# A change to a kernel

A Trainium2 kernel in Tile for eight cores. Each change is traced through the code before it is run; then its result is given, and at the end why.

## The inputs

From the reference program:

~~~python
kernel_name = 'mk_prb_d2_jaxref_r4_8b3d3a'
~~~

The reference program's inputs, by name, type and shape, before any split over the cores:

~~~text
L0_attn_x: bfloat16 [8, 1024, 256]
L0_attn_Wq: bfloat16 [256, 256]
L0_attn_Wk: bfloat16 [256, 256]
L0_attn_Wv: bfloat16 [256, 256]
L0_attn_Wo: bfloat16 [256, 256]
L0_ffn_W_gate: bfloat16 [256, 8]
L0_ffn_b_gate: bfloat16 [8]
L0_ffn_W1: bfloat16 [8, 256, 256]
L0_ffn_b1: bfloat16 [8, 256]
L0_ffn_W2: bfloat16 [8, 256, 256]
L0_ffn_b2: bfloat16 [8, 256]
L1_attn_Wq: bfloat16 [256, 256]
L1_attn_Wk: bfloat16 [256, 256]
L1_attn_Wv: bfloat16 [256, 256]
L1_attn_Wo: bfloat16 [256, 256]
L1_attn_bo: bfloat16 [256]
L1_ffn_We: bfloat16 [8, 256, 256]
L1_ffn_be: bfloat16 [8, 256]
L1_ffn_Wg: bfloat16 [256, 8]
L1_ffn_bg: bfloat16 [8]
~~~

## The kernel

This version passes the check below.

~~~python
from concourse import mybir, bass
AF = mybir.ActivationFunctionType
ALU = mybir.AluOpType
bf = mybir.dt.bfloat16
f32 = mybir.dt.float32
u32 = mybir.dt.uint32
NO_SYNC = mybir.DependencyInfo(mybir.DependencyClass.NoSync, mybir.DependencyReason.DATA)
def input_shard_spec():
    return {"L0_attn_x": (("core_a", "core_b", "hbm"), None, None)}
class K:
    def __init__(self, tc, ins, out):
        self.tc, self.nc, self.ins, self.out = tc, tc.nc, ins, out
    def consts(self):
        nc, cp = self.nc, self.cp
        ident = self.ident = cp.tile([128, 128], bf, name="ident")
        nc.gpsimd.memset(ident[:], 1.0)
        nc.gpsimd.affine_select(ident[:], ident[:], pattern=[[-1, 128]], compare_op=ALU.is_equal, fill=0.0, base=0, channel_multiplier=1)
        par = cp.tile([128, 4], f32, name="par")
        self.even = cp.tile([128, 1], f32, name="even")
        self.odd = cp.tile([128, 1], f32, name="odd")
        nc.gpsimd.memset(par[:], 1.0)
        nc.gpsimd.affine_select(par[:], par[:], pattern=[[-32, 4]], compare_op=ALU.is_ge, fill=0.0, base=0, channel_multiplier=1)
        nc.gpsimd.affine_select(par[:], par[:], pattern=[[32, 4]], compare_op=ALU.is_ge, fill=0.0, base=15, channel_multiplier=-1)
        nc.vector.reduce_sum(self.even[:], par[:], axis=mybir.AxisListType.X)
        nc.vector.tensor_scalar(self.odd[:], self.even[:], -1.0, 1.0, op0=ALU.mult, op1=ALU.add)
        self.mhalf = cp.tile([128, 4], f32, name="mhalf")
        nc.gpsimd.memset(self.mhalf[:], -0.5)
        self.iota = cp.tile([128, 8], f32, name="iota")
        self.V = []
        for l in range(2):
            v = cp.tile([128, 8, 16, 17], bf, name=f"V{l}")
            self.V.append(v)
        nc.gpsimd.memset(self.V[0][:, :, :, 16:17], 1.0)
        self.wpad = []
        for l in range(2):
            w = cp.tile([128, 4, 128], bf, name=f"wpad{l}")
            self.wpad.append(w)
    def load(self):
        nc, cp, ins = self.nc, self.cp, self.ins
        self.x = []
        xv = ins["L0_attn_x"][0].rearrange("(i p) d -> p i d", p=128)
        for g in range(2):
            self.x.append(cp.tile([128, 4, 256], bf, name=f"x{g}"))
        stage = self.stp.tile([128, 32, 256], bf, name="stage")
        self.raw = {}
        def attn_w(l, i, n, eng):
            t = stage[:, 8 * l + 2 * i:8 * l + 2 * i + 2, :]
            eng.dma_start(out=t, in_=ins[f"L{l}_attn_{n}"][:, :].rearrange("(a p) m -> p a m", p=128))
            self.raw[n, l] = t
        nc.sync.dma_start(out=self.x[0][:, 0:2, :], in_=xv[:, 0:2, :])
        nc.scalar.dma_start(out=self.x[0][:, 2:4, :], in_=xv[:, 2:4, :])
        attn_w(0, 0, "Wq", nc.sync)
        attn_w(0, 1, "Wk", nc.scalar)
        attn_w(0, 2, "Wv", nc.sync)
        nc.scalar.dma_start(out=self.x[1][:], in_=xv[:, 4:8, :])
        self.Wg, self.bg = [], []
        self.brow = []
        for l in range(2):
            self.Wg.append(cp.tile([128, 2, 8], bf, name=f"Wg{l}"))
            self.bg.append(cp.tile([128, 8], bf, name=f"bg{l}"))
            self.brow.append(cp.tile([128, 256], bf, name=f"brow{l}"))
        self.b1 = cp.tile([128, 8, 2], bf, name="b1")
        self.b2 = cp.tile([8, 256], bf, name="b2")
        self.W1 = cp.tile([128, 8, 2, 256], bf, name="W1")
        self.W2 = cp.tile([128, 8, 2, 256], bf, name="W2")
        self.We = cp.tile([128, 8, 2, 256], bf, name="We")
        self.bpad = stage[:, 16:24, :].rearrange("p e (a c) -> p e a c", c=128)
        def gate_w(l, wn, bn):
            nc.sync.dma_start(out=self.Wg[l][:], in_=ins[wn][:, :].rearrange("(a p) e -> p a e", p=128))
            nc.sync.dma_start(out=self.bg[l][:], in_=ins[bn][:].partition_broadcast(128))
        def big(t, n):
            v = ins[n][:, :, :].rearrange("e (a p) h -> p e a h", p=128)
            for q in range(4):
                nc.sync.dma_start(out=t[:, 2 * q:2 * q + 2], in_=v[:, 2 * q:2 * q + 2])
        gate_w(0, "L0_ffn_W_gate", "L0_ffn_b_gate")
        big(self.W1, "L0_ffn_W1")
        nc.sync.dma_start(out=self.b1[:], in_=ins["L0_ffn_b1"][:, :].rearrange("e (a p) -> p e a", p=128))
        nc.sync.dma_start(out=self.b2[:], in_=ins["L0_ffn_b2"][:, :])
        attn_w(0, 3, "Wo", nc.sync)
        big(self.W2, "L0_ffn_W2")
        for i, n in enumerate(("Wq", "Wk", "Wv", "Wo")):
            attn_w(1, i, n, nc.sync)
        gate_w(1, "L1_ffn_Wg", "L1_ffn_bg")
        big(self.We, "L1_ffn_We")
    def late_consts(self):
        nc = self.nc
        for l in range(2):
            nc.gpsimd.memset(self.wpad[l][:], 0.0)
            nc.gpsimd.memset(self.wpad[l][:, :, 8:9], 1.0)
            nc.gpsimd.memset(self.brow[l][:], 0.0)
        nc.sync.dma_start(out=self.brow[1][0:8, :], in_=self.ins["L1_ffn_be"][:, :])
        nc.sync.dma_start(out=self.brow[1][8:9, :], in_=self.ins["L1_attn_bo"][:].unsqueeze(0))
        for e in range(8):
            nc.gpsimd.memset(self.iota[:, e:e + 1], float(e))
        nc.gpsimd.memset(self.V[1][:, :, :, 16:17], 1.0)
        nc.gpsimd.memset(self.bpad, 0.0)
        for e in range(8):
            nc.gpsimd.tensor_copy(self.bpad[:, e, :, e:e + 1], self.b1[:, e, :].unsqueeze(2))
        yield 0.0
    def gtile(self, shape, dt, name):
        return self.gp.tile(shape, dt, name=name, tag="g")
    def transpose_weights(self, l, names, evac):
        nc = self.nc
        for n in names:
            raw = self.raw[n, l]
            ps = self.gtile([128, 2, 256], bf, "wT_ps")
            for mb in range(2):
                for nb in range(2):
                    nc.tensor.transpose(ps[:, mb, nb * 128:(nb + 1) * 128], raw[:, nb, mb * 128:(mb + 1) * 128], self.ident[:])
            t = self.cp.tile([128, 2, 256], bf, name=f"{n}T{l}")
            evac(t[:], ps[:])
            self.WT[n, l] = t
            yield 0.4
    def bias_prep(self):
        nc = self.nc
        while self.slot < 8:
            yield None
        bp = self.bpad
        self.nb1 = self.cp.tile([128, 8, 2], f32, name="nb1")
        nc.vector.tensor_scalar(self.nb1[:], self.b1[:], -1.0, None, op0=ALU.mult)
        ps = self.gtile([128, 256], f32, "b2ps")
        for e in range(8):
            for hb in range(2):
                nc.tensor.matmul(ps[:], bp[:, e, hb, :], self.W2[:, e, hb, :], start=(e + hb == 0), stop=(e == 7 and hb == 1))
        nc.vector.tensor_tensor(self.brow[0][0:8, :], ps[0:8, :], self.b2[:], op=ALU.add)
        yield 0.9
    def ln_proj(self, l, h):
        nc = self.nc
        g, o = h // 2, 2 * (h % 2)
        first = l == 0 and h == 0
        while l == 1 and h not in self.fdone:
            yield None
        src = self.x[g] if l == 0 else self.r[0, g]
        st = self.sp.tile([128, 2, 6], f32, name="st")
        mv = self.sp.tile([128, 2, 2], f32, name="mv")
        ve = self.sp.tile([128, 2], f32, name="ve")
        rs = self.sp.tile([128, 2], f32, name="rs")
        xn = self.wp.tile([128, 2, 256], bf, name="xn")
        for i in range(2):
            nc.vector.bn_stats(st[:, i, :], src[:, o + i, :])
            nc.vector.bn_aggr(mv[:, i, :], st[:, i, :])
        nc.vector.tensor_scalar(ve[:], mv[:, :, 1], 1e-5, None, op0=ALU.add)
        nc.gpsimd.tensor_tensor(rs[:], ve[:], self.mhalf[:, 0:2], op=ALU.pow)
        for i in range(2):
            nc.vector.tensor_scalar(xn[:, i, :], src[:, o + i, :], mv[:, i, 0:1], rs[:, i:i + 1], op0=ALU.subtract, op1=ALU.mult)
        yield 0.1
        yield from self.after(2)
        ps = self.gtile([128, 2, 256], bf, "xT_ps")
        for i in range(2):
            for c in range(2):
                nc.tensor.transpose(ps[:, c, i * 128:(i + 1) * 128], xn[:, i, c * 128:(c + 1) * 128], self.ident[:])
        if h % 2 == 0:
            self.xT[l, g] = self.xp.tile([128, 2, 512], bf, name="xT")
        xT = self.xT[l, g][:, :, o * 128:(o + 2) * 128]
        nc.vector.tensor_copy(xT, ps[:])
        yield 0.3
        yield from self.after(1)
        for f in range(2):
            fs = slice(f * 128, (f + 1) * 128)
            pqk = self.gtile([128, 2, 256], f32, "pqk")
            for j, n in enumerate(("Wq", "Wk")):
                for mb in range(2):
                    nc.tensor.matmul(pqk[:, j, :], self.WT[n, l][:, mb, fs], xT[:, mb, :], start=(mb == 0), stop=(mb == 1))
            q = self.qp.tile([128, 2, 256], bf, name="q")
            k = self.kp.tile([128, 256], bf, name="k")
            nc.vector.tensor_scalar(q[:, 0, :], pqk[:, 0, :], self.even[:], None, op0=ALU.mult)
            if first:
                nc.scalar.activation(q[:, 1, :], pqk[:, 0, :], AF.Copy, scale=self.odd[:])
            else:
                nc.vector.tensor_scalar(q[:, 1, :], pqk[:, 0, :], self.odd[:], None, op0=ALU.mult)
            nc.vector.tensor_copy(k[:], pqk[:, 1, :])
            self.Q[l, h, f], self.Kt[l, h, f] = q, k
            yield 0.53
        pv = self.gtile([128, 2, 256], f32, "pv")
        for j in range(2):
            for mb in range(2):
                nc.tensor.matmul(pv[:, j, :], xT[:, mb, j * 128:(j + 1) * 128], self.WT["Wv", l][:, mb, :], start=(mb == 0), stop=(mb == 1))
        nc.vector.tensor_copy(self.V[l][:, 2 * h:2 * h + 2, :, 0:16], pv[:].rearrange("p j (h d) -> p j h d", d=16))
        self.Vdone.add((l, h))
        yield 0.53
    def scores(self, slot):
        nc = self.nc
        l, h, f, kb = slot
        q0 = 128 if kb == 2 * h + 1 else 0
        S = [self.Sp.tile([128, 2, 512], f32, name="S")[:, :, 0:2 * (256 - q0)] for _ in range(2)]
        K, Q = self.Kt[l, kb // 2, f], self.Q[l, h, f]
        for r in (2, 3, 0, 1):
            rr = slice(32 * r, 32 * r + 32)
            nc.tensor.matmul(S[r // 2][:, r % 2, :], K[rr, (kb % 2) * 128:(kb % 2 + 1) * 128], Q[rr, :, q0:256],
                             start=True, stop=True, tile_position=(32 * r, 0))
        return S
    def exps(self, slot, S):
        nc = self.nc
        l, h, f, kb = slot
        w = 128 if kb == 2 * h + 1 else 256
        P = []
        for s in range(2):
            p = self.pp.tile([128, 2, 2, w], bf, name="P", tag="P")
            nc.scalar.activation(p[:].rearrange("p r a q -> p r (a q)"), S[s], AF.Exp, scale=0.25)
            if kb >= 2 * h:
                ap = p[:, :, :, 0:128]
                nc.gpsimd.affine_select(ap, ap, pattern=[[0, 2], [0, 2], [1, 128]], compare_op=ALU.is_ge, fill=0.0, base=0, channel_multiplier=-1)
            P.append(p)
        return P
    def pv(self, l, h, f, Ps):
        nc = self.nc
        O = self.gtile([128, 2, 8, 17], f32, "O")
        first, n = True, 0
        for kb in range(2 * h + 2):
            while len(Ps) < min(kb + 2, 2 * h + 2):
                yield None
            P = Ps[kb]
            last = kb == 2 * h + 1
            for qi in ((1,) if last else (0, 1)):
                for hh in range(8):
                    r, par = hh // 2, hh % 2
                    col = 0 if last else 128 * qi
                    nc.tensor.matmul(O[:, qi, hh, :], P[r // 2][:, r % 2, par, col:col + 128], self.V[l][:, kb, 8 * f + hh, :],
                                     start=first, stop=(kb == 2 * h + qi), skip_group_check=True)
                    first = False
            if kb % 4 == 3 or last:
                yield 0.4 * (kb % 4) + 0.2
        la = self.lall[:, l, h, f]
        rl = self.sp.tile([128, 2, 8], f32, name="rl")
        if f == 0:
            self.osb[l, h] = self.op.tile([128, 2, 256], bf, name="osb")
        nc.vector.tensor_scalar(la, O[:, :, :, 16], 1e-12, None, op0=ALU.max)
        nc.vector.reciprocal(rl[:], la)
        nc.vector.tensor_tensor(self.osb[l, h][:, :, f * 128:(f + 1) * 128].rearrange("p q (h d) -> p q h d", d=16),
                                O[:, :, :, 0:16], rl[:].unsqueeze(3).to_broadcast([128, 2, 8, 16]), op=ALU.mult)
    def attention(self):
        slots = [(l, h, f, kb) for l in range(2) for h in range(4) for f in range(2) for kb in range(2 * h + 2)]
        Ps = {}
        self.need(lambda: slots[0][:3] in self.Q)
        S = self.scores(slots[0])
        for n, slot in enumerate(slots):
            self.slot = n
            l, h, f, kb = slot
            u = slot[:3]
            Ps.setdefault(u, []).append(self.exps(slot, S))
            if n + 1 < len(slots):
                nx = slots[n + 1]
                self.need(lambda: nx[:3] in self.Q)
                S = self.scores(nx)
            if kb == (0 if u == slots[-1][:3] else 2 * h + 1):
                self.pvq.append((u, self.pv(*u, Ps[u])))
            self.fill(1.65 if n < 46 else 1.25)
        self.slot += 1
        while self.pvq:
            self.pump()
    def gate(self, l, g):
        nc = self.nc
        while (l, 2 * g + 1) not in self.Vdone:
            yield None
        xT = self.xT[l, g]
        ps = self.gtile([128, 4, 8], f32, "lg_ps")
        for i in range(4):
            for mb in range(2):
                nc.tensor.matmul(ps[:, i, :], xT[:, mb, i * 128:(i + 1) * 128], self.Wg[l][:, mb, :], start=(mb == 0), stop=(mb == 1))
        lg = self.sp.tile([128, 4, 8], f32, name="lg")
        nc.vector.tensor_tensor(lg[:], ps[:], self.bg[l][:].unsqueeze(1).to_broadcast([128, 4, 8]), op=ALU.add)
        mx = self.sp.tile([128, 4, 8], f32, name="mx")
        ix = self.sp.tile([128, 4, 8], u32, name="ix")
        for i in range(4):
            nc.vector.max(mx[:, i, :], lg[:, i, :])
            nc.vector.max_index(ix[:, i, :], mx[:, i, :], lg[:, i, :])
        yield 0.25
        ixf = self.sp.tile([128, 4, 2], f32, name="ixf")
        nc.vector.tensor_copy(ixf[:], ix[:, :, 0:2])
        if l == 0:
            gv = mx
        else:
            gv = self.sp.tile([128, 4, 2], f32, name="gv")
            d = self.sp.tile([128, 4], f32, name="d")
            ed = self.sp.tile([128, 4], f32, name="ed")
            nc.vector.tensor_tensor(d[:], mx[:, :, 1], mx[:, :, 0], op=ALU.subtract)
            nc.scalar.activation(ed[:], d[:], AF.Exp)
            nc.vector.tensor_scalar(d[:], ed[:], 1.0, None, op0=ALU.add)
            nc.vector.reciprocal(gv[:, :, 0], d[:])
            nc.vector.tensor_tensor(gv[:, :, 1], gv[:, :, 0], ed[:], op=ALU.mult)
        oh = self.sp.tile([128, 4, 2, 8], f32, name="oh")
        nc.vector.tensor_tensor(oh[:], self.iota[:].unsqueeze(1).unsqueeze(1).to_broadcast([128, 4, 2, 8]),
                                ixf[:].unsqueeze(3).to_broadcast([128, 4, 2, 8]), op=ALU.is_equal)
        nc.vector.tensor_tensor(oh[:], oh[:], gv[:, :, 0:2].unsqueeze(3).to_broadcast([128, 4, 2, 8]), op=ALU.mult)
        wpad = self.wpad[l]
        nc.vector.tensor_tensor(wpad[:, :, 0:8], oh[:, :, 0, :], oh[:, :, 1, :], op=ALU.add)
        yield 0.1
        yield from self.after(2)
        pt = self.gtile([128, 4, 128], bf, "wT2_ps")
        for i in range(4):
            nc.tensor.transpose(pt[:, i, :], wpad[:, i, :], self.ident[:])
        wT = self.wp.tile([128, 512], bf, name="wT")
        nc.vector.tensor_copy(wT[:], pt[:].rearrange("p i t -> p (i t)"))
        dr = self.drp.tile([8, 512], bf, name=f"wd{l}{g}")
        nc.sync.dma_start(out=dr[:, :], in_=wT[0:8, :])
        wbc = self.bp.tile([128, 8, 512], bf, name="wbc")
        nc.sync.dma_start(out=wbc[:], in_=dr[:, :].partition_broadcast(128))
        self.wT[l, g], self.wbc[l, g], self.gslot[l, g] = wT, wbc, self.slot
        yield 0.3
    def moe(self, l, g):
        nc = self.nc
        while (l, g) not in self.wbc or self.slot < self.gslot[l, g] + 4:
            yield None
        xT, wT, wbc = self.xT[l, g], self.wT[l, g], self.wbc[l, g]
        hs = self.hp.tile([128, 8, 2, 512], bf, name="hs")
        for e in range(8):
            if l == 0:
                for hb in range(2):
                    ph = self.gtile([128, 512], f32, "ph")
                    for mb in range(2):
                        nc.tensor.matmul(ph[:], self.W1[:, e, mb, hb * 128:(hb + 1) * 128], xT[:, mb, :], start=(mb == 0), stop=(mb == 1))
                    nc.vector.scalar_tensor_tensor(hs[:, e, hb, :], ph[:], self.nb1[:, e, hb:hb + 1], wbc[:, e, :], op0=ALU.max, op1=ALU.mult)
                    yield 0.53
            else:
                nc.vector.tensor_tensor(hs[:, e], xT[:], wbc[:, e, :].unsqueeze(1).to_broadcast([128, 2, 512]), op=ALU.mult)
                yield 0.1
        W = self.W2 if l == 0 else self.We
        src = self.x[g] if l == 0 else self.r[0, g]
        r = self.rp.tile([128, 4, 256], f32, name="r")
        for i in range(4):
            ts = slice(i * 128, (i + 1) * 128)
            py = self.gtile([128, 256], f32, "py")
            nc.tensor.matmul(py[:], wT[:, ts], self.brow[l][:], start=True, stop=False)
            for e in range(8):
                for hb in range(2):
                    nc.tensor.matmul(py[:], hs[:, e, hb, ts], W[:, e, hb, :], start=False, stop=(e == 7 and hb == 1))
                if e % 2:
                    yield 0.55
            nc.vector.tensor_tensor(r[:, i, :], py[:], src[:, i, :], op=ALU.add)
        self.r[l, g] = r
    def fin(self, l, h):
        nc = self.nc
        g, o = h // 2, 2 * (h % 2)
        while (l, g) not in self.r:
            yield None
        yield from self.after(1)
        osb, r = self.osb[l, h], self.r[l, g]
        pt = self.gtile([128, 2, 2, 128], bf, "oT_ps")
        for c in range(2):
            for j in range(2):
                nc.tensor.transpose(pt[:, j, c, :], osb[:, j, c * 128:(c + 1) * 128], self.ident[:])
        oT = self.wp.tile([128, 2, 2, 128], bf, name="oT")
        nc.vector.tensor_copy(oT[:], pt[:])
        yield 0.3
        yield from self.after(1)
        po = self.gtile([128, 2, 256], f32, "po")
        for j in range(2):
            for c in range(2):
                nc.tensor.matmul(po[:, j, :], oT[:, j, c, :], self.WT["Wo", l][:, c, :], start=(c == 0), stop=(c == 1))
        if l == 0:
            dst = r[:, o:o + 2, :]
        else:
            self.ob[h] = self.obp.tile([128, 2, 256], bf, name="ob")
            dst = self.ob[h][:]
        nc.vector.tensor_tensor(dst, po[:], r[:, o:o + 2, :], op=ALU.add)
        self.fdone.add(h)
        yield 0.3
        if l == 1:
            self.share(h)
            self.shared.add(h)
            yield 0.1
    def share(self, h):
        tc, nc = self.tc, self.nc
        ev = self.ep.tile([128, 8, 2, 256], bf, name="ev")
        with tc.collective(replica_groups=[list(range(8))], shared_outs=[ev[:]], sems=1) as cc:
            inc = cc.remote_dma_broadcast_einops(ev[:], self.ob[h][:], remote_sem=cc.sems[0], repeat="R p i d -> S p R i d")
            cc.wait_inc(cc.sems[0], inc, acquire=[ev[:]])
        for i in range(2):
            t = 256 * h + 128 * i
            (nc.sync, nc.scalar)[i].dma_start(out=self.out[:, t:t + 128, :].rearrange("r p d -> p r d"), in_=ev[:, :, i, :])
    def add(self, name, gen, bulk=False):
        self.queues[bulk].append((name, gen))
    def after(self, n):
        s = self.slot + (n if self.slot > 3 else 0)
        while self.slot < s and not self.rush:
            yield None
    def step(self, bulk):
        q = self.queues[bulk]
        for item in list(q):
            c = next(item[1], -1)
            if c == -1:
                q.remove(item)
                print("filler", item[0], "done at", self.slot)
            elif c is not None:
                return c
            elif bulk:
                return None
    def pump(self):
        while self.pvq:
            key, gen = self.pvq[0]
            self.need(lambda: (key[0], key[1]) in self.Vdone)
            c = next(gen, -1)
            if c != -1:
                return c
            self.pvq.pop(0)
            if key[2] == 1:
                self.done(*key[:2])
    def fill(self, cost):
        self.bank = min(self.bank + cost, 1.5 * cost)
        while self.bank > 0:
            c = [self.pump()]
            for bulk in (False, True):
                if self.bank > sum(x or 0 for x in c):
                    c.append(self.step(bulk))
            if not any(x is not None for x in c):
                break
            self.bank -= sum(x or 0 for x in c)
    def need(self, ready):
        if not ready(): print("FORCED", self.slot, [n for n, _ in self.queues[0]], [n for n, _ in self.queues[1]])
        stuck = 0
        while not ready():
            self.rush = self.step(False) is None
            if self.rush:
                self.step(True)
                stuck += 1
                assert stuck < 200
        self.rush = False
    def run(self):
        from contextlib import ExitStack
        tc, nc = self.tc, self.nc
        with ExitStack() as es:
            pool = lambda n, b: es.enter_context(tc.sbuf_pool(name=n, bufs=b))
            self.cp, self.sp, self.wp = pool("const", 1), pool("small", 4), pool("work", 3)
            self.xp, self.qp, self.kp = pool("xT", 3), pool("q", 6), pool("k", 12)
            self.pp, self.op = pool("P", 22), pool("osb", 3)
            self.bp, self.hp, self.rp = pool("wbc", 2), pool("hs", 1), pool("r", 3)
            self.stp = pool("stage", 1)
            self.ep, self.obp = pool("ev", 2), pool("ob", 2)
            self.drp = es.enter_context(tc.tile_pool(name="dr", bufs=1, space=bass.MemoryType.DRAM))
            self.Sp = es.enter_context(tc.psum_pool(name="S", bufs=3))
            self.gp = es.enter_context(tc.psum_pool(name="g", bufs=2))
            self.WT, self.xT, self.Q, self.Kt = {}, {}, {}, {}
            self.gslot = {}
            self.Vdone, self.shared, self.fdone = set(), set(), set()
            self.osb, self.wT, self.wbc, self.r, self.ob = {}, {}, {}, {}, {}
            self.rush = False
            self.queues, self.pvq, self.bank, self.credit, self.slot = ([], []), [], 0.0, 1.5, 0
            self.load()
            with tc.high_priority():
                self.consts()
            self.lall = self.cp.tile([128, 2, 4, 2, 2, 8], f32, name="lall")
            with tc.manual_schedule(engines={mybir.EngineType.PE}):
                self.main()
    def done(self, l, h):
        self.add(f"f{l}{h}", self.fin(l, h))
        if l == 0:
            self.add(f"p1{h}", self.ln_proj(1, h))
            if h % 2:
                self.add(f"g1{h // 2}", self.gate(1, h // 2))
    def main(self):
        nc = self.nc
        ve = lambda o, i: nc.vector.tensor_copy(o, i)
        self.add("wT", self.transpose_weights(0, ("Wq", "Wk", "Wv"), lambda o, i: nc.scalar.copy(o, i)))
        self.add("p00", self.ln_proj(0, 0))
        self.add("p01", self.ln_proj(0, 1))
        self.add("late", self.late_consts())
        self.add("p02", self.ln_proj(0, 2))
        self.add("p03", self.ln_proj(0, 3))
        self.add("g00", self.gate(0, 0))
        self.add("g01", self.gate(0, 1))
        self.add("wTo", self.transpose_weights(0, ("Wo",), ve), bulk=True)
        self.add("bias", self.bias_prep(), bulk=True)
        self.add("m00", self.moe(0, 0), bulk=True)
        self.add("wT1", self.transpose_weights(1, ("Wq", "Wk", "Wv", "Wo"), ve), bulk=True)
        self.add("m01", self.moe(0, 1), bulk=True)
        self.add("m10", self.moe(1, 0), bulk=True)
        self.add("m11", self.moe(1, 1), bulk=True)
        self.attention()
        self.need(lambda: 3 in self.shared)
def kernel(tc, ins, outs):
    K(tc, ins, outs[0]).run()
~~~

## The check

Each version is built for the chip and then run in the instruction-level simulator with its race detector on. The run must end, and the outputs must be finite and agree with the reference within bounds. A version can fail by a data race, a semaphore race, a deadlock, NaN or inf, wrong values, a read of memory that it has not written, or a refusal by the build. The simulator fills memory that was never written with NaN and refuses most reads of bytes that still belong to an earlier tile. Tile gives a tile its slot at its first write; tiles of one tag take their slots in the order in which the code first writes them, while other ready work may be reordered; a deadlock over slots is found when the kernel is built.

## Change 1, to the kernel above

~~~diff
--- before.py
+++ after.py
@@ -61,6 +61,7 @@
             self.brow.append(cp.tile([128, 256], bf, name=f"brow{l}"))
         self.b1 = cp.tile([128, 8, 2], bf, name="b1")
         self.b2 = cp.tile([8, 256], bf, name="b2")
+        self.be, self.bo = cp.tile([8, 256], bf, name="be"), cp.tile([1, 256], bf, name="bo")
         self.W1 = cp.tile([128, 8, 2, 256], bf, name="W1")
         self.W2 = cp.tile([128, 8, 2, 256], bf, name="W2")
         self.We = cp.tile([128, 8, 2, 256], bf, name="We")
@@ -84,19 +85,26 @@
         big(self.We, "L1_ffn_We")
     def late_consts(self):
         nc = self.nc
+        nc.sync.dma_start(out=self.be[:], in_=self.ins["L1_ffn_be"][:, :])
+        nc.sync.dma_start(out=self.bo[:], in_=self.ins["L1_attn_bo"][:].unsqueeze(0))
+        for e in range(8):
+            nc.gpsimd.memset(self.iota[:, e:e + 1], float(e))
         for l in range(2):
+            yield 0.05
+            yield from self.after(1)
             nc.gpsimd.memset(self.wpad[l][:], 0.0)
             nc.gpsimd.memset(self.wpad[l][:, :, 8:9], 1.0)
             nc.gpsimd.memset(self.brow[l][:], 0.0)
-        nc.sync.dma_start(out=self.brow[1][0:8, :], in_=self.ins["L1_ffn_be"][:, :])
-        nc.sync.dma_start(out=self.brow[1][8:9, :], in_=self.ins["L1_attn_bo"][:].unsqueeze(0))
         for e in range(8):
-            nc.gpsimd.memset(self.iota[:, e:e + 1], float(e))
+            yield 0.05
+            if e % 2:
+                yield from self.after(1)
+            nc.gpsimd.memset(self.bpad[:, e], 0.0)
+            nc.gpsimd.tensor_copy(self.bpad[:, e, :, e:e + 1], self.b1[:, e, :].unsqueeze(2))
         nc.gpsimd.memset(self.V[1][:, :, :, 16:17], 1.0)
-        nc.gpsimd.memset(self.bpad, 0.0)
-        for e in range(8):
-            nc.gpsimd.tensor_copy(self.bpad[:, e, :, e:e + 1], self.b1[:, e, :].unsqueeze(2))
-        yield 0.0
+        nc.sync.dma_start(out=self.brow[1][0:8, :], in_=self.be[:])
+        nc.sync.dma_start(out=self.brow[1][8:9, :], in_=self.bo[:])
+        self.late = True
     def gtile(self, shape, dt, name):
         return self.gp.tile(shape, dt, name=name, tag="g")
     def transpose_weights(self, l, names, evac):
@@ -113,7 +121,7 @@
             yield 0.4
     def bias_prep(self):
         nc = self.nc
-        while self.slot < 8:
+        while self.slot < 8 or not self.late:
             yield None
         bp = self.bpad
         self.nb1 = self.cp.tile([128, 8, 2], f32, name="nb1")
@@ -141,10 +149,12 @@
             nc.vector.bn_aggr(mv[:, i, :], st[:, i, :])
         nc.vector.tensor_scalar(ve[:], mv[:, :, 1], 1e-5, None, op0=ALU.add)
         nc.gpsimd.tensor_tensor(rs[:], ve[:], self.mhalf[:, 0:2], op=ALU.pow)
+        yield 0.05
+        yield from self.after(1)
         for i in range(2):
             nc.vector.tensor_scalar(xn[:, i, :], src[:, o + i, :], mv[:, i, 0:1], rs[:, i:i + 1], op0=ALU.subtract, op1=ALU.mult)
-        yield 0.1
-        yield from self.after(2)
+        yield 0.05
+        yield from self.after(1)
         ps = self.gtile([128, 2, 256], bf, "xT_ps")
         for i in range(2):
             for c in range(2):
@@ -244,7 +254,8 @@
                 S = self.scores(nx)
             if kb == (0 if u == slots[-1][:3] else 2 * h + 1):
                 self.pvq.append((u, self.pv(*u, Ps[u])))
-            self.fill(1.65 if n < 46 else 1.25)
+            w = 0.45 if kb == 2 * h + 1 else 1.0
+            self.fill(w * (1.6 if n < 46 else 1.4))
         self.slot += 1
         while self.pvq:
             self.pump()
@@ -297,11 +308,12 @@
         nc.sync.dma_start(out=wbc[:], in_=dr[:, :].partition_broadcast(128))
         self.wT[l, g], self.wbc[l, g], self.gslot[l, g] = wT, wbc, self.slot
         yield 0.3
-    def moe(self, l, g):
-        nc = self.nc
-        while (l, g) not in self.wbc or self.slot < self.gslot[l, g] + 4:
-            yield None
-        xT, wT, wbc = self.xT[l, g], self.wT[l, g], self.wbc[l, g]
+    def hidden(self, l, g):
+        nc = self.nc
+        before = {(0, 1): (0, 0), (1, 0): (0, 1), (1, 1): (1, 0)}.get((l, g))
+        while (l, g) not in self.wbc or (self.slot < self.gslot[l, g] + 5 and not self.rush) or (before and before not in self.r):
+            yield None
+        xT, wbc = self.xT[l, g], self.wbc[l, g]
         hs = self.hp.tile([128, 8, 2, 512], bf, name="hs")
         for e in range(8):
             if l == 0:
@@ -313,7 +325,13 @@
                     yield 0.53
             else:
                 nc.vector.tensor_tensor(hs[:, e], xT[:], wbc[:, e, :].unsqueeze(1).to_broadcast([128, 2, 512]), op=ALU.mult)
-                yield 0.1
+                yield 0.3
+        self.hs[l, g] = hs
+    def moe(self, l, g):
+        nc = self.nc
+        while (l, g) not in self.hs:
+            yield None
+        hs, wT = self.hs[l, g], self.wT[l, g]
         W = self.W2 if l == 0 else self.We
         src = self.x[g] if l == 0 else self.r[0, g]
         r = self.rp.tile([128, 4, 256], f32, name="r")
@@ -396,7 +414,7 @@
             if key[2] == 1:
                 self.done(*key[:2])
     def fill(self, cost):
-        self.bank = min(self.bank + cost, 1.5 * cost)
+        self.bank = min(self.bank + cost, cost + 0.3)
         while self.bank > 0:
             c = [self.pump()]
             for bulk in (False, True):
@@ -430,16 +448,16 @@
             self.Sp = es.enter_context(tc.psum_pool(name="S", bufs=3))
             self.gp = es.enter_context(tc.psum_pool(name="g", bufs=2))
             self.WT, self.xT, self.Q, self.Kt = {}, {}, {}, {}
-            self.gslot = {}
+            self.gslot, self.hs = {}, {}
             self.Vdone, self.shared, self.fdone = set(), set(), set()
             self.osb, self.wT, self.wbc, self.r, self.ob = {}, {}, {}, {}, {}
-            self.rush = False
+            self.rush = self.late = False
             self.queues, self.pvq, self.bank, self.credit, self.slot = ([], []), [], 0.0, 1.5, 0
             self.load()
             with tc.high_priority():
                 self.consts()
             self.lall = self.cp.tile([128, 2, 4, 2, 2, 8], f32, name="lall")
-            with tc.manual_schedule(engines={mybir.EngineType.PE}):
+            with tc.manual_schedule(engines={mybir.EngineType.PE, mybir.EngineType.DVE, mybir.EngineType.Pool}):
                 self.main()
     def done(self, l, h):
         self.add(f"f{l}{h}", self.fin(l, h))
@@ -447,12 +465,15 @@
             self.add(f"p1{h}", self.ln_proj(1, h))
             if h % 2:
                 self.add(f"g1{h // 2}", self.gate(1, h // 2))
+                self.add(f"h1{h // 2}", self.hidden(1, h // 2))
     def main(self):
         nc = self.nc
         ve = lambda o, i: nc.vector.tensor_copy(o, i)
         self.add("wT", self.transpose_weights(0, ("Wq", "Wk", "Wv"), lambda o, i: nc.scalar.copy(o, i)))
-        self.add("p00", self.ln_proj(0, 0))
-        self.add("p01", self.ln_proj(0, 1))
+        for h in range(2):
+            p = self.ln_proj(0, h)
+            next(p)
+            self.add(f"p0{h}", p)
         self.add("late", self.late_consts())
         self.add("p02", self.ln_proj(0, 2))
         self.add("p03", self.ln_proj(0, 3))
@@ -460,8 +481,10 @@
         self.add("g01", self.gate(0, 1))
         self.add("wTo", self.transpose_weights(0, ("Wo",), ve), bulk=True)
         self.add("bias", self.bias_prep(), bulk=True)
+        self.add("h00", self.hidden(0, 0), bulk=True)
         self.add("m00", self.moe(0, 0), bulk=True)
         self.add("wT1", self.transpose_weights(1, ("Wq", "Wk", "Wv", "Wo"), ve), bulk=True)
+        self.add("h01", self.hidden(0, 1), bulk=True)
         self.add("m01", self.moe(0, 1), bulk=True)
         self.add("m10", self.moe(1, 0), bulk=True)
         self.add("m11", self.moe(1, 1), bulk=True)
~~~

### Trace

1. Hunks in order.
- load: adds const tiles `be` [8,256] and `bo` [1,256], bf16.
- late_consts: the two DMAs go through `be`/`bo`; iota moves to the front; yields and `after(1)` waits now split the memsets of `wpad`, `brow`, `bpad`; `self.late` is set last.
- bias_prep: also waits for `self.late`.
- ln_proj: a yield and `after(1)` between the pow and the `xn` writes.
- attention: the fill cost becomes 0.45 or 1.0 times 1.6 or 1.4.
- moe is split into `hidden` (tag hs, bufs=1) and `moe`, with `self.hs`.
- fill: the cap becomes `cost + 0.3`.
- run: DVE and Pool join PE under `manual_schedule`.
- done/main: queue entries for hidden; `next(p)` on p00 and p01.

2. Space, in bytes per partition. Const: 50816 before, and 1024 more gives 51840. Stage 16384 makes 68224; small 3968 makes 72192; work 9216 makes 81408; xT, q and k at 6144 each make 99840. P 45056 makes 144896; osb 3072 makes 147968; wbc 16384 makes 164352; hs 16384 makes 180736. r 12288 makes 193024; ev 16384 makes 209408; ob 2048 makes 211456. The Trainium skill's SBUF page gives about 208 KiB usable, so about 1,400 bytes remain. It fits on the printed tiles.

3. hs with one buffer: can `hidden(0,1)` write before `moe(0,0)` has read? The guard `before and before not in self.r` holds it, and `self.r[l, g] = r` is the last line of `moe`. (1,0) and (1,1) follow the same chain. No slot cycle there.

4. DVE and Pool now follow code order, so a tile written before its predecessor's last reader in code can deadlock. The tight one is osb with three buffers: osb(0,3) reuses osb(0,0), whose reader `fin(0,0)` waits for r[0,0]. Hidden plus moe for (0,0) cost about 8.5 + 8.8 from roughly slot 11, at about 1.6 a slot less some 7 for pv up to slot 31. They end near the middle twenties, ahead of the write at about slot 32. k (12) and q (6) evict tiles whose scores are already written. No cycle is found.

5. late_consts is now split. Who uses what it writes? `gate` reads `iota`, writes `wpad[:, :, 0:8]`, then transposes all of `wpad`. `iota` is filled before the first yield. `wpad[0]` is zeroed only after `yield 0.05` and `yield from self.after(1)`. Question: can g00 write its weights before that memset? `gate` tests only `(l, 2 * g + 1) not in self.Vdone`; it has no test of `self.late`. The queue order must decide.

6. The queue by hand. Before slot 0, `need` runs wT and p00 up to Q[0,0,0].
- Slot 0: bank 1.6. p00 0.53 and wTo 0.4 leave 0.67; p00's pv 0.53 leaves 0.14 (bias yields None); p00 ends and p01 gives 0.05, leaving 0.09; p01 0.3 leaves -0.21.
- Slot 1: cost 0.72, bank 0.51; pump yields 0.6, nothing else runs, -0.09.
- Slot 2: bank 1.51; pump finishes; p01 takes 0.53 three times, leaving -0.08. Vdone now holds (0,1).
- Slot 3: cost 0.72, bank 0.64; pump 0.6; 0.64 > 0.6, so `step(False)` runs: p01 ends, late does its DMAs and iota and yields 0.05. Bank is -0.01 and the loop stops.

7. Slot 4: bank 1.59. Pump ends pv and `done(0, 0)` appends f00 and p10.
- late resumes in `after(1)`. `s = self.slot + (n if self.slot > 3 else 0)` gives 5, so it yields None.
- p02 gives 0.05 and is then blocked until slot 5; likewise p03.
- The next pass finds late, p02 and p03 all None, so g00 runs: Vdone has (0,1). It emits the logits, max and index, and yields 0.25.
- The pass after that reaches `nc.vector.tensor_tensor(wpad[:, :, 0:8], oh[:, :, 0, :], oh[:, :, 1, :], op=ALU.add)` and yields 0.1. Bank is still 1.14.
- g00 then enters `after(2)`, s = 6.

8. Slot 5: late stands ahead in the queue and its wait is met. It issues `nc.gpsimd.memset(self.wpad[l][:], 0.0)` for l = 0, after the gate's write in code. Tile orders the write after the write on the same tile, so the memset lands second and wipes the weights. Column 8 becomes 1.0.

9. Slot 6: g00 transposes `wpad`. Rows 0 to 7 of `wT` are zero, and `wbc[0,0]` is zero. `hidden(0,0)` multiplies by zero, so hs is finite zeros; in `moe(0,0)`, `wT` times `brow[0]` picks only row 8, which is zero for layer 0. The r of tokens 0 to 511 lacks the whole layer-0 expert output. All bytes read were written, every access is ordered, and nothing becomes NaN.

10. Remaining places. `bpad` and `brow[0]`: bias waits for `self.late`, which closes both, and h00 follows bias in the bulk queue, so `nb1` exists in time. g01 waits for p03, past slot 5, so its weights survive. `wpad[1]` and `brow[1]` are used only in layer 1, long after late ends near slot 11. `be` at partitions 0 to 7 and `bo` at 0 are DMA sources, written by DMAs into the same tiles and so tracked. `rs` and `mv` of p00 and p01 stay live across a yield within four buffers.

11. Weighing: the one fault found is certain, since the order of `gate` against the memset is fixed by the Python trace, not by the scheduler. No earlier build fault was found; the tightest space sum fits and no slot cycle shows. The forecast is finite but wrong outputs, because the first half of the tokens loses its layer-0 MoE term, and layer 1 carries that on.

Verdict before the run: it gives wrong values (chance of passing: 4 in 100).

### Result

The version deadlocked.

~~~text
concourse.bass_interp.DeadlockException: Deadlock detected!
Tile pqk_2012 (needed by I-2013, InstMatmult from kernel.py::173) is waiting for a slot of tag 'g' of pool 'g' (bufs=2); all of that tag's slots are held by O_1987, py_1800.
If the tiles on a line above must be live at the same time, raise bufs= for their tag or give some of them another tag.
Core 0, ins I-2014, InstMatmult from kernel.py::173 deadlocked waiting for instruction I-2013, InstMatmult from kernel.py::173 to start in instruction I-2014
Core 0, ins I-2015, InstMatmult from kernel.py::173 deadlocked waiting for instruction I-2014, InstMatmult from kernel.py::173 to start in instruction I-2015
Core 0, ins I-2019, InstTensorScalarPtr from kernel.py::176 deadlocked waiting for instruction I-2016, InstMatmult from kernel.py::173 to complete in instruction I-2019
Core 0, ins I-2019, InstTensorScalarPtr from kernel.py::176 deadlocked waiting for instruction I-2014, InstMatmult from kernel.py::173 to complete in instruction I-2019
Core 0, ins I-2020, InstTensorScalarPtr from kernel.py::180 deadlocked waiting for instruction I-2016, InstMatmult from kernel.py::173 to complete in instruction I-2020
Core 0, ins I-2020, InstTensorScalarPtr from kernel.py::180 deadlocked waiting for instruction I-2019, InstTensorScalarPtr from kernel.py::176 to start in instruction I-2020
Core 0, ins I-2021, InstTensorCopy from kernel.py::181 deadlocked waiting for instruction I-2016, InstMatmult from kernel.py::173 to complete in instruction I-2021
Core 0, ins I-2021, InstTensorCopy from kernel.py::181 deadlocked waiting
~~~

## Trying a fix

The message says `pqk_2012` needs a `g` slot, both held by `O_1987` and `py_1800`. Twenty-four numbers separate the tiles: the 24 matmuls of an `h = 0` O, so only its evacuation is missing. `pv` yields before it. Adding DVE to `manual_schedule` sets this off: I-2019 waits for I-2016, and O's evacuation stands behind it. `moe` also keeps `py` open across yields. This repair leaves one `g` slot free at every yield; closing `py` before yielding also covers a half-summed O, which early O evacuation would not. The same slip threatens osb(1,1), which reuses osb(0,2) perhaps before `fin(0,2)`; a fourth buffer, paid for by unused stage rows 24 to 31, removes it. Steps 7 to 9 also hold: the patch clears `wpad[0]` before late's first yield, ahead of the gate's write.

~~~diff
--- before.py
+++ after.py
@@ -42,5 +42,5 @@
         for g in range(2):
             self.x.append(cp.tile([128, 4, 256], bf, name=f"x{g}"))
-        stage = self.stp.tile([128, 32, 256], bf, name="stage")
+        stage = self.stp.tile([128, 24, 256], bf, name="stage")
         self.raw = {}
         def attn_w(l, i, n, eng):
@@ -91,9 +91,9 @@
             nc.gpsimd.memset(self.iota[:, e:e + 1], float(e))
         for l in range(2):
-            yield 0.05
-            yield from self.after(1)
             nc.gpsimd.memset(self.wpad[l][:], 0.0)
             nc.gpsimd.memset(self.wpad[l][:, :, 8:9], 1.0)
             nc.gpsimd.memset(self.brow[l][:], 0.0)
+            yield 0.05
+            yield from self.after(1)
         for e in range(8):
             yield 0.05
@@ -343,7 +343,7 @@
                 for hb in range(2):
                     nc.tensor.matmul(py[:], hs[:, e, hb, ts], W[:, e, hb, :], start=False, stop=(e == 7 and hb == 1))
-                if e % 2:
-                    yield 0.55
             nc.vector.tensor_tensor(r[:, i, :], py[:], src[:, i, :], op=ALU.add)
+            for _ in range(4):
+                yield 0.55
         self.r[l, g] = r
     def fin(self, l, h):
@@ -441,5 +441,5 @@
             self.cp, self.sp, self.wp = pool("const", 1), pool("small", 4), pool("work", 3)
             self.xp, self.qp, self.kp = pool("xT", 3), pool("q", 6), pool("k", 12)
-            self.pp, self.op = pool("P", 22), pool("osb", 3)
+            self.pp, self.op = pool("P", 22), pool("osb", 4)
             self.bp, self.hp, self.rp = pool("wbc", 2), pool("hs", 1), pool("r", 3)
             self.stp = pool("stage", 1)
~~~

At every yield only O can now hold a `g` slot, and every other tile is evacuated before its generator yields. The charges stay four times 0.55, so the filler order hardly moves. Late's first step precedes g00 in the queue, so the gate's weights survive. With four osb buffers, each reuse follows its `fdone` guard. Space falls from 211456 to 208384 bytes. The remaining risk is a reuse cycle in q, k or P, or over the broadcasts; counts speak against it. Chance of passing: 82 in 100.

The patched version passed the check.

The run confirms that the build finds no slot cycle and the values agree; the patched version was not run on a chip. The patch cures the fault for the check and keeps the manual schedule of DVE and Pool. It gives up fillers between the matmuls of one `py`. The `osb`, stage and `wpad` hunks were not tested alone. `pv` still yields before it reads `O`, so another `g` tile kept across a yield could bring the fault back.

## Why change 1 failed

An engine under `manual_schedule` follows the order in which the code writes its instructions. A tile left unread across a `yield` therefore keeps its slot until code after the resume, and whatever another generator writes in between stands ahead of that read. Before the change only PE was bound this way. The passing kernel had the same yields; its pacing, a DVE outside the manual schedule, or both let it through, with no structural guard.

On a chip. The build stops while the instructions are being ordered, so no program exists and nothing reaches a chip.

The trace in hindsight. Step 4 saw that DVE and Pool now follow code order, but counted only osb, k and q; it never counted tag `g`, so step 11's "no slot cycle shows" had no basis. It never asked whether each `g` tile is emptied before the next yield. `yield 0.4 * (kb % 4) + 0.2` before the reads of `O`, and `if e % 2:` before the add from `py`, show that two are not.

The finding of steps 5 to 9 recounts correctly for slots 0 to 5: `g00` writes `wpad` in slot 4 and the memset is issued in slot 5. The wrong values it predicts were not seen in a run, since the build stopped first. In the patched version `gate` still has no test of `self.late`, but `wpad[0]` is cleared before the first yield of `late`, which stands ahead of `g00` in the queue.

To carry over. When a change puts another engine under a manual schedule or re-paces interleaved generators, list the tiles of a shared tag that can stay unread across a yield at the same time and compare that count, plus one for the next writer, with `bufs`.
